# A change to a kernel

A Trainium2 kernel in raw Bass. Each change is traced through the code before it is run; then its result is given, and at the end why.

## The inputs

From the reference program:

~~~python
kernel_name = 'mk_adaln_d1_jaxref_r4_dd7f69'
_drawn_inputs = setup_inputs
def setup_inputs(seed: int=0):
    np.random.seed(seed)
    _w = jnp.asarray
    def _L0_attn_setup():
        import jax, jax.numpy as jnp
        import numpy as np
        BH = 32
        BW = 32
        key = jax.random.key(seed)
        k1, k2, k3, k4 = jax.random.split(key, 4)
        B, S, K, N = (2, 512, 1024, 1024)
        data = jax.random.normal(k1, (B, S, K), dtype=jnp.float32)
        weight = jax.random.normal(k2, (N, K), dtype=jnp.float32) * 0.02
        bias = jax.random.normal(k3, (N,), dtype=jnp.float32) * 0.02
        Nb, Kb = (N // BH, K // BW)
        block_on = jax.random.uniform(k4, (Nb, Kb)) < 0.3
        mask = jnp.repeat(jnp.repeat(block_on, BH, axis=0), BW, axis=1).astype(jnp.int32)
        return {'data': data, 'mask': mask, 'weight': weight, 'bias': bias}
    _L0_attn_in = _L0_attn_setup()
    def _L0_ffn_setup():
        import jax, jax.numpy as jnp
        import numpy as np
        D_MODEL = 1024
        D_FF = 2752
        def _dequant_matmul(x, w_int, s):
            w = w_int.astype(jnp.float32) * s
            return x @ w.T
        key = jax.random.key(seed)
        ks = jax.random.split(key, 7)
        x = jax.random.normal(ks[0], (4, 512, D_MODEL), dtype=jnp.float32)
        gate_w = jax.random.randint(ks[1], (D_FF, D_MODEL), -128, 128, dtype=jnp.int32)
        up_w = jax.random.randint(ks[2], (D_FF, D_MODEL), -128, 128, dtype=jnp.int32)
        down_w = jax.random.randint(ks[3], (D_MODEL, D_FF), -128, 128, dtype=jnp.int32)
        gate_s = jax.random.uniform(ks[4], (D_FF, 1), dtype=jnp.float32) * 0.01
        up_s = jax.random.uniform(ks[5], (D_FF, 1), dtype=jnp.float32) * 0.01
        down_s = jax.random.uniform(ks[6], (D_MODEL, 1), dtype=jnp.float32) * 0.01
        return {'x': x, 'gate_w': gate_w, 'gate_s': gate_s, 'up_w': up_w, 'up_s': up_s, 'down_w': down_w, 'down_s': down_s}
    _L0_ffn_in = _L0_ffn_setup()
    _L0_c = _w((lambda *s: np.random.randn(*s).astype(np.float32) * 0.05)(1, 1024))
    _L0_wmod = _w((lambda *s: np.random.randn(*s).astype(np.float32) * 0.05)(1024, 6 * 1024) * 1024 ** (-0.5))
    _d = {'L0_attn_data': _L0_attn_in['data'], 'L0_attn_mask': _L0_attn_in['mask'], 'L0_attn_weight': _L0_attn_in['weight'], 'L0_attn_bias': _L0_attn_in['bias'], 'L0_ffn_gate_w': _L0_ffn_in['gate_w'], 'L0_ffn_gate_s': _L0_ffn_in['gate_s'], 'L0_ffn_up_w': _L0_ffn_in['up_w'], 'L0_ffn_up_s': _L0_ffn_in['up_s'], 'L0_ffn_down_w': _L0_ffn_in['down_w'], 'L0_ffn_down_s': _L0_ffn_in['down_s'], 'L0_c': _L0_c, 'L0_wmod': _L0_wmod}
    _x0 = _d['L0_attn_data']
    _d['L0_attn_data'] = jax.random.normal(jax.random.fold_in(jax.random.key(seed), 1), (1, 2048, 1024), dtype=_x0.dtype)
    del _x0
    return _d
def setup_inputs(seed=0):
    import zlib
    import numpy as np
    out = dict(_drawn_inputs(seed))
    spreads = {}
    factors = {'L0_attn_bias': 7.937}
    for name, (base, spread) in spreads.items():
        noise = np.random.default_rng([zlib.crc32(name.encode()), seed]).standard_normal(out[name].shape)
        drawn = base * np.exp(spread * noise) if base else spread * noise
        out[name] = jnp.asarray(drawn.astype(out[name].dtype))
    for name, factor in factors.items():
        out[name] = (out[name] * factor).astype(out[name].dtype)
    return out
~~~

## The kernel

This version passes the check below. Parts that the changes do not touch are left out, as marked.

~~~python
from contextlib import ExitStack
import concourse.bass as bass
from concourse import mybir
F32 = mybir.dt.float32
F16 = mybir.dt.float16
I32 = mybir.dt.int32
ALU = mybir.AluOpType
ACT = mybir.ActivationFunctionType
AXX = mybir.AxisListType.X
P = 128
EPS = 1e-5
GATE_FLOOR = 0.25
def adaln_kernel(nc, data, mask, weight, bias, gate_w, gate_s, up_w, up_s, down_w, down_s, c_in, wmod, out):
    T, D = data.shape[1], data.shape[2]
    F = gate_w.shape[0]
    Q = 32
    A = P // Q
    KT = D // P
    KA = D // A
    NT = T // P
    H = 512
    FT = F // P
    FL = F - FT * P
    FA = FT * Q
    assert FL == P // 2 and FT % 2 == 1 and D == 2 * H and KA == KT * Q and NT == 16 and FT == 21
    NB = D // Q
    FC = 3
# ... lines 28 to 34 stand in the diff
    NC = 7
    HE = NC * 2 * H
    B11, B21, T1, B22, T3, T2, T4 = range(NC)
# ... lines 38 to 40 left out
    x1_d = nc.dram_tensor("x1_scratch", (NT, P, D), F32).ap()
# ... lines 42 to 52 left out
    with ExitStack() as ctx:
        ctx.enter_context(nc.allow_non_contiguous_dma(reason="the scales of the weights, once, 22 KB"))
        def sem(name):
            return ctx.enter_context(nc.semaphore(name))
        small = ctx.enter_context(nc.sbuf_tensor("small", [P, SMALL], F32))
        ident = ctx.enter_context(nc.sbuf_tensor("ident", [P, P], F32))[:, :]
        WORK = nc.sbuf_bytes_remaining // 64 * 64
        work = ctx.enter_context(nc.sbuf_tensor("work", [P, WORK // 4], F32))
        def at(o, nbytes, dt=F32):
            assert o % 4 == 0 and nbytes % 4 == 0 and o + nbytes <= WORK, (o, nbytes, WORK)
            v = work[:, o // 4:(o + nbytes) // 4]
            return v if dt == F32 else v.bitcast(dt)
# ... lines 65 to 67 left out
        O_BC0 = 0
        O_WC = O_BC0 + NJ * 2 * HE
# ... lines 70 to 72 left out
        O_X = O_GBS + 4 * D
# ... lines 74 to 90 left out
        xt = [at(o + 4 * D * k, 4 * D) for k in range(2)]
        o += 2 * 4 * D
        O_XG = o
        xg = [at(o + 4 * D * k, 4 * D) for k in range(2)]
        o += 2 * 4 * D
        O_X1 = o
        x1 = [at(o + 4 * D * k, 4 * D) for k in range(2)]
        o += 2 * 4 * D
        O_Z1 = o
        z1, z2 = at(o, 4 * D), at(o + 4 * D, 4 * D)
        o += 2 * 4 * D
        O_HF = o
        hf = [at(o + 4 * D * k, 4 * D) for k in range(2)]
        o += 2 * 4 * D
        tb = at(o, 4 * D)
        o += 4 * D
        O_GA = o
        ga, gab = at(o, 4 * D), at(o + 4 * D, 4 * D)
# ... lines 109 to 128 left out
        QL = 2 * NT - 1
        HQ = H // 2
# ... lines 131 to 134 left out
        PIECE = KT * H
        unit16 = [at(4 * PIECE * k, 4 * PIECE) for k in range(5)]
        late = at(O_X + 4 * KT * D + 2 * 4 * D, 4 * PIECE)
        mid = at(O_Z1 + 4 * D, 4 * PIECE)
        o = 5 * 4 * PIECE
        msum = at(o, 4 * NB * KT)
        o += 4 * NB * KT
# ... lines 142 to 153 stand in the diff
            assert used[0] <= SMALL
            return small[:, used[0] - n:used[0]]
        NF = FT + 1
        cvec = cols(KT)
        csil = cols(KT)
        colm = cols(4 * KT)
        sgs = cols(NF)
# ... lines 161 to 169 stand in the diff
        two = cols(1)
        share = cols(1)
        bmx = cols(4)
        bma = cols(4)
        b1, g1, p1, s1, i1, b2, u2, p2, s2, i2 = (cols(1) for _ in range(10))
        pA = ctx.enter_context(nc.psum_tensor("pA", [P, 4, H], F32))
        pB = ctx.enter_context(nc.psum_tensor("pB", [P, 4, H], F32))
# ... lines 177 to 182 left out
        rowp = [pB[:, 2:4, :].rearrange("p h n -> p (h n)"), pB[:, 2:4, :].rearrange("p h n -> p (h n)")]
# ... lines 184 to 190 left out
        scales_loaded = sem("scales_loaded")
        bias_loaded = sem("bias_loaded")
        down_s_loaded = sem("down_s_loaded")
        piece_loaded = [sem(f"piece_loaded{m}") for m in range(12)]
        row_summed = sem("row_summed")
# ... lines 196 to 203 stand in the diff
        w_loaded = [sem(f"w_loaded{r}") for r in range(KT)]
        mask_summed = sem("mask_summed")
        mask_total = sem("mask_total")
        mask_bits = sem("mask_bits")
        w_masked = [sem(f"w_masked{r}") for r in range(KT)]
        w_turned = sem("w_turned")
        wT_ready = sem("wT_ready")
        cols1_ready = sem("cols1_ready")
# ... lines 212 to 214 left out
        bounds_in = sem("bounds_in")
        bounds_out = sem("bounds_out")
        dve_step = sem("dve_step")
        pool_step = sem("pool_step")
        x_loaded = [sem(f"x_loaded{k}") for k in range(2)]
        mv_done = [sem(f"mv_done{k}") for k in range(2)]
        ve_done = [sem(f"ve_done{k}") for k in range(2)]
        rstd_done = [sem(f"rstd_done{k}") for k in range(2)]
        z_done = [sem(f"z_done{k}") for k in range(2)]
# ... lines 224 to 226 left out
        xg_ready = sem("xg_ready")
        attn_done = sem("attn_done")
        pair_free = sem("pair_free")
        x1_ready = sem("x1_ready")
        x1_stored = [sem(f"x1_stored{k}") for k in range(2)]
        hf_ready = sem("hf_ready")
        sums_ready = sem("sums_ready")
        hi_ready = sem("hi_ready")
        lo_ready = sem("lo_ready")
        stage_stored = sem("stage_stored")
# ... lines 237 to 263 left out
        scaled = sem("scaled")
        res_ready = sem("res_ready")
# ... lines 266 to 273 stand in the diff
        GROUPS += [(c, b) for c in range(SK, FT - SK) for b in range(2)]
        GROUPS += [(c, b) for b in range(2) for c in range(FT - SK, FT)]
        NG = len(GROUPS)
        TAIL_BEFORE = {GROUPS.index((FT - SK, 1)): 0, NG - 1: 1}
        NWC = 4
# ... lines 279 to 302 left out
            return n
        def trn_of(u):
# ... lines 305 to 325 stand in the diff
            eng.tensor_tensor(w, w, bits, ALU.mult).then_inc(w_masked[r], 1)
        def combos_of(t):
# ... lines 328 to 333 left out
        def _(sp):
            def load_x(t):
                sp.dma_start(xt[par(t)], x_v[t]).then_inc(x_loaded[par(t)], 16)
            def load_piece(m):
                if m in (4, 6):
                    sp.wait_ge(row_summed, m // 2 - 1)
                elif m in (5, 7):
# ... lines 341 to 352 stand in the diff
                kind, c, g = UNITS[u]
                s = u % 2
                if u >= 2:
                    sp.wait_ge(unit_turned, u - 1)
                for a in range(A):
                    rows = stg[s][Q * a:Q * (a + 1)]
                    if kind == "gu":
                        sp.dma_start(rows.rearrange("p (b k) -> p b k", b=A), gu_v[g][c, a]).then_inc(unit_loaded[s], 16)
# ... lines 361 to 375 left out
            load_piece(2)
            load_piece(3)
            for g in range(2):
                for r in range(4 * g, 4 * g + 4):
# ... lines 380 to 401 stand in the diff
            for u in range(EARLY, EARLY + 2):
                load_unit(u)
            sp.wait_ge(attn_done, NT)
# ... lines 405 to 407 left out
            sp.wait_ge(lo_ready, NT)
            sp.wait_ge(hi_ready, NT)
# ... lines 410 to 427 left out
            load_h2(0)
            sp.wait_ge(p3_done, NG)
            load_h2(1)
            load_h2(2)
            for k in range(2):
                sp.wait_ge(x1_stored[k], 16 * NT // 2)
            def load_x1(g):
                if g >= 4:
                    sp.wait_ge(res_stored[g % 4], 16 * (g // 4))
                sp.dma_start(io[g % 4], x1_d[g // 2, :, (g % 2) * H:(g % 2 + 1) * H]).then_inc(x1_loaded[g % 4], 16)
            for g in range(4):
                load_x1(g)
            for g in range(2 * NT):
# ... lines 441 to 463 left out
        def _(pool):
# ... lines 465 to 479 left out
            def link(*ins):
                for i in ins:
                    i.then_inc(pool_step, 1)
                steps[0] += len(ins)
# ... lines 484 to 492 stand in the diff
            rstd_of(0, 0)
# ... lines 494 to 523 stand in the diff
                pool.wait_ge(sums_ready, 4 * n + 1)
                pool.tensor_tensor(b12, b12, b11, ALU.subtract).then_inc(sums_ready, 1)
                pool.wait_ge(sums_ready, 4 * n + 2)
                pool.tensor_tensor(t2, b22, b12, ALU.subtract).then_inc(sums_ready, 1)
                pool.wait_ge(sums_ready, 4 * n + 3)
                pool.wait_ge(hi_ready, r)
                pool.wait_ge(lo_ready, r)
                pool.tensor_tensor(b21, b21, t2, ALU.subtract).then_inc(sums_ready, 1)
            def pair_sums(c):
                w = wc[c % NWC]
                pool.wait_ge(unit_cast, UNITS.index(("gu", c, 1)) + 1)
                pool.tensor_tensor(w[:, S1], w[:, S3], w[:, A22], ALU.add).then_inc(pool_sum, 1)
                pool.wait_ge(pool_sum, 3 * c + 1)
                pool.tensor_tensor(w[:, S2], w[:, S1], w[:, A11], ALU.subtract).then_inc(pool_sum, 1)
                pool.tensor_tensor(w[:, S3], w[:, A11], w[:, S3], ALU.subtract).then_inc(pool_sum, 1)
# ... lines 539 to 567 stand in the diff
                    pool.wait_ge(x1_ready, t + 1)
# ... lines 569 to 577 stand in the diff
                c, b = GROUPS[g]
# ... lines 579 to 613 left out
        def _(act):
# ... lines 615 to 627 stand in the diff
            act.wait_ge(acc_used, 2)
            act.activation(colm[:, 0:KT], colp[:, 0:KT], ACT.Copy).then_inc(cols1_ready, 1)
            act.activation(colm[:, KT:2 * KT], colp[:, KT:2 * KT], ACT.Copy, bias=1.0).then_inc(cols1_ready, 1)
            act.wait_ge(cols1_ready, 2)
            def shift_scale(dst, src, L):
                for c in range(KT):
                    last = act.activation(dst[:, c, :], src[:, c, :], ACT.Identity,
                                          scale=colm[:, (2 * L + 1) * KT + c:(2 * L + 1) * KT + c + 1],
                                          bias=colm[:, 2 * L * KT + c:2 * L * KT + c + 1])
                return last
            z1T_c = z1T.rearrange("p h (c t) -> p (h c) t", t=P)
            z2T_c = z2T.rearrange("p h (c t) -> p (h c) t", t=P)
# ... lines 640 to 650 left out
            for n in range(2 * KT):
                half, r = n % 2, TURNS[n // 2]
# ... lines 653 to 685 stand in the diff
                if kind == "gu":
                    if c == 0 and g == 0:
                        wait_summed(act, 11)
                    if c == NWC - 1 and g == 0:
                        for k in range(2):
                            act.wait_ge(x1_stored[k], 16 * NT // 2)
                        act.wait_ge(z_done[1], NT)
                    if c >= NWC and g == 0:
                        act.wait_ge(p3_done, last_group_of(c - NWC) + 1)
                    dst = wc[c % NWC][:, (A11, S3)[g]:(A11, S3)[g] + 2]
                    act.activation(dst.rearrange("p m c f -> p (m c f)"), trn_of(u), ACT.Copy).then_inc(unit_cast, 1)
                elif kind == "tail":
                    act.wait_ge(p3_done, last_group_of(c - NWC) + 1)
                    act.activation(wc[c % NWC][:, 0:2].rearrange("p m c f -> p (m c f)"), trn_of(u), ACT.Copy)\
                       .then_inc(unit_cast, 1)
                else:
                    if dn_index[u]:
                        act.wait_ge(down_stored, 16 * dn_index[u])
                    if kind == "dn":
                        act.activation(dcast[:, 0:CF * P], trn_of(u)[:, 0:CF * P], ACT.Copy).then_inc(unit_cast, 1)
# ... lines 706 to 736 stand in the diff
            def take(dst, src):
                return act.activation(dst, src, ACT.Copy)
            def hi_of(g, half):
# ... lines 740 to 742 left out
                act.activation(h2o[g % 2][half][:, 0], up[half].rearrange("p (j t) -> p j t", j=NJ), ACT.Copy,
                               scale=1.0 / LO).then_inc((hi1_ready, hi2_ready)[half], 1)
            def silu_of(g, half):
                c, _ = GROUPS[g]
# ... lines 747 to 749 left out
            def tail_of(blk, half):
# ... lines 751 to 756 left out
                ps = tail_bank[half]
# ... lines 758 to 811 left out
        def _(pe):
            def transpose(L, t):
                z, dst, taken = ((z1, z1T, hT1_ready), (z2, z2T, hf_ready))[L]
                zc = z.rearrange("p (c k) -> p c k", c=KT)
                pe.wait_ge(z_done[L], t + 1)
                if t >= 1:
                    pe.wait_ge(taken, t)
                for c in range(KT):
                    last = pe.transpose(dst[:, c // 4, (c % 4) * P:(c % 4 + 1) * P], zc[:, c], ident)
                last.then_inc(t_done[L], 1)
            def attend(t, h, ks=range(KT)):
                if h == 0:
                    pe.wait_ge(hT1_ready, t + 1)
                    if t in (2, 3):
                        pe.wait_ge(evacuated, t - 1)
                    elif t >= 4:
                        pe.wait_ge(pair_free, t - 3)
                for c in ks:
                    last = pe.matmul(pA[:, 2 * par(t) + h, :], hT1[par(t)][:, c, :], wT[:, c, h * H:(h + 1) * H],
                                     start=(c == 0), stop=(c == KT - 1))
                if h == 1 and c == KT - 1:
                    last.then_inc(attn_done, 1)
# ... lines 834 to 844 left out
            def gate_row(v, dst):
                for h in range(2):
                    wait_summed(pe, 2 * v + h)
                for h in range(2):
                    last = pe.matmul(dst[:, h * H:(h + 1) * H], two.to_broadcast([P, P]), acc[v][:, h * H:(h + 1) * H],
                                     start=True, stop=True)
                last.then_inc(acc_used, 1)
# ... lines 852 to 857 left out
            def row_sum(v):
                pe.wait_ge(piece_loaded[2 * v], 16)
                w = mp[2 * v].rearrange("p (t n) -> p t n", t=KT)
                for t in range(KT):
                    last = pe.matmul(rowsum[v], csil[:, t:t + 1].to_broadcast([P, P]), w[:, t],
                                     start=(t == 0), stop=(t == KT - 1))
                last.then_inc(row_summed, 1)
            def turn_rows(n):
                r = TURNS[n]
                pe.wait_ge(w_masked[r], 1)
                for half in range(2):
                    if n:
                        pe.wait_ge(wT_ready, 2 * n + half - 1)
                    for c in range(4):
                        d = 4 * half + c
                        last = pe.transpose(turned[half][:, P * c:P * (c + 1)], wst[r][:, P * d:P * (d + 1)], ident)
                    last.then_inc(w_turned, 1)
# ... lines 875 to 883 left out
            for n in range(4):
# ... lines 885 to 901 stand in the diff
                if t <= LAST - 1:
# ... lines 903 to 913 stand in the diff
                    attend(t, 1)
                if t == 4:
# ... lines 916 to 923 stand in the diff
                    for c in range(KT // 2):
                        for s in range(2):
                            begin = first and i == 0 and c == 0 and s == 0
                            last = pe.matmul(ps, w[:, m, c], bc[b][:, mv_, s, c], start=begin,
                                             stop=(i == n - 1 and c == KT // 2 - 1 and s == 1), skip_group_check=True)
                last.then_inc(done, 1)
# ... lines 930 to 1021 left out
        def _(dve):
            steps = [0]
            def link(*ins):
                for i in ins:
                    i.then_inc(dve_step, 1)
                steps[0] += len(ins)
                dve.wait_ge(dve_step, steps[0])
            def stats(L, t, src):
# ... lines 1030 to 1045 stand in the diff
            def norm1(t):
                stats1(t)
# ... lines 1048 to 1062 stand in the diff
                dve.wait_ge(evacuated, t + 1)
                link(dve.tensor_tensor(x1[t], x1[t], ga, ALU.mult))
                finish(t)
            def turn_unit(u):
# ... lines 1067 to 1070 left out
                if kind in ("gu", "tail"):
                    if u == EARLY + 1:
                        dve.wait_ge(t_done[0], NT)
                    dve.transpose(trn_of(u).rearrange("p (c b i) -> p c b i", c=KT, b=A),
                                  s.rearrange("p (b c i) -> p c b i", b=A, c=KT)).then_inc(unit_turned, 1)
                elif kind == "dn":
                    n = A * CF * Q
                    dve.transpose(trn_of(u)[:, 0:n].rearrange("p (c b i) -> p c b i", c=CF, b=A),
                                  s[:, 0:n].rearrange("p (b c i) -> p c b i", b=A, c=CF)).then_inc(unit_turned, 1)
                else:
# ... lines 1081 to 1096 stand in the diff
                link(dve.tensor_scalar(dst.bitcast(I32), src.bitcast(I32), 0x7FFFFFFF, None, ALU.bitwise_and))
                link(dve.scalar_tensor_tensor(out=dst, in0=dst, scalar=2 * GATE_FLOOR, in1=tmp_row,
                                              op0=ALU.max, op1=ALU.mult))
            def sum_half(v, h):
                m = 2 * v + h
                dve.wait_ge(piece_loaded[m], 16)
                if v == 2:
                    dve.wait_ge(acc_used, 1)
                if v == 3:
                    dve.wait_ge(w_turned, KT)
# ... lines 1107 to 1120 stand in the diff
                    dve.tensor_reduce(msum[:, NB * r:NB * (r + 1)], mst[r].rearrange("p (b i) -> p b i", i=Q), AXX, ALU.add)\
                       .then_inc(mask_summed, 1)
                dve.wait_ge(mask_total, g + 1)
                dve.tensor_scalar(msum[:, 4 * NB * g:4 * NB * (g + 1)], sump[g], 0.0, None, ALU.is_gt)\
                   .then_inc(mask_bits, 1)
                dve.wait_ge(mask_bits, g + 1)
# ... lines 1127 to 1130 left out
            norm1(0)
            dve.wait_ge(silu_c_done, 1)
            sum_half(0, 1)
# ... lines 1134 to 1143 stand in the diff
                dve.wait_ge(bias_loaded, 16)
                dve.tensor_tensor(gab, gab, ga, ALU.mult).then_inc(ga_ready, 1)
                dve.wait_ge(ga_ready, 1)
            s_b, one_cb = colm[:, 2 * KT:3 * KT], colm[:, 3 * KT:4 * KT]
            def bound_of(k, v):
                m = mag[:, 0:v.shape[1]]
                link(dve.scalar_tensor_tensor(out=m, in0=v, scalar=-1.0, in1=v, op0=ALU.mult, op1=ALU.max))
                dve.tensor_reduce(bmx[:, k:k + 1], m, AXX, ALU.max).then_inc(bounds_in, 1)
                dve.wait_ge(bounds_in, (k + 2) % 4 + 1)
# ... lines 1153 to 1159 left out
            def scales():
# ... lines 1161 to 1176 left out
                dve.tensor_scalar(one_cb, one_cb, s1, None, ALU.mult).then_inc(cols2_ready, 1)
                dve.tensor_scalar(s_b, s_b, s1, None, ALU.mult).then_inc(cols2_ready, 1)
            def gate_b():
                dve.wait_ge(acc_used, 6)
                clamp_gate(gbs, gb_sign, rowp[1])
# ... lines 1182 to 1228 stand in the diff
            def hi_plus(dst, ps, snap):
                return dve.tensor_tensor(dst, ps, snap, ALU.add)
            def times(g, half):
                c, _ = GROUPS[g]
                dve.wait_ge((silu1_ready, silu2_ready)[half], g + 1)
                dve.wait_ge((up1_ready, up2_ready)[half], g + 1)
                dve.scalar_tensor_tensor(out=up[half], in0=up[half], scalar=sus[:, c:c + 1], in1=gate[half],
                                         op0=ALU.mult, op1=ALU.mult).then_inc((prod1_ready, prod2_ready)[half], 1)
# ... lines 1237 to 1243 left out
            def tail_of(blk, half):
                n = 2 * blk + half
                lo_h, up_h = slice(0, FL), slice(FL, P)
                ps = tail_bank[half]
# ... lines 1248 to 1343 left out
~~~

## The check

Each version is built for the chip and then run in the instruction-level simulator with its race detector on. The run must end, and the outputs must be finite and agree with the reference within bounds. A version can fail by a data race, a semaphore race, a deadlock, NaN or inf, wrong values, a read of memory that it has not written, or a refusal by the build. The simulator fills memory that was never written with NaN and refuses most reads of bytes that still belong to an earlier tile.

## Change 1, to the kernel above

~~~diff
--- before.py
+++ after.py
@@ -28,7 +28,7 @@
     CF = FT // FC
     LO = 2048.0
     W_MAX = 128.0
-    SMALL = 208
+    SMALL = 224
     LAST = NT - 1
     NBLK = 2
     NJ = 4
@@ -142,12 +142,17 @@
         assert o + 2 * 4 * D <= O_GBS and O_X + 4 * KT * D + 2 * 4 * D + 4 * PIECE == O_R2
         mst = [b_[:, D * k:D * (k + 1)].bitcast(I32) for b_ in (late, unit16[4]) for k in range(4)]
         wst = [mid[:, D * k:D * (k + 1)] for k in range(4)] + [ga, gab] + [at(o + 4 * D * k, 4 * D) for k in range(2)]
-        mp = [unit16[k] for k in (0, 1, 2, 3, 0, 1, 2, 3, 4, 0)] + [at(O_WC, 4 * PIECE)] * 2
+        mp = [unit16[k] for k in (0, 1, 2, 3, 0, 1, 2, 3, 4, 0, 1)] + [at(O_WC, 4 * PIECE)]
         o = O_GA + 2 * 4 * D
         acc_a = at(o, 4 * D)
         blk1 = at(o + 4 * D, 4 * P)
         assert 4 * D <= 2 * D + 4 * H and 4 * P <= 2 * H
         acc = [acc_a, gbs, acc_a, hf[0], acc_a, gbs]
+        x1_late = [late[:, D * k:D * (k + 1)] for k in range(4)]
+        o = O_BC0 + 3 * 2 * HE
+        hf_late = [at(o + 4 * D * k, 4 * D) for k in range(2)]
+        tb_late = at(o + 2 * 4 * D, 4 * D)
+        assert 3 * 4 * D <= 2 * HE
         used = [0]
         def cols(n):
             used[0] += n
@@ -161,9 +166,9 @@
         sus = cols(NF)
         mag = cols(NF)
         bnst = [cols(12) for _ in range(2)]
-        mv = [[cols(2)] * 2, [cols(2), cols(2)]]
+        mv = [[cols(2)] * 6, [cols(2) for _ in range(6)]]
         ve = [cols(1) for _ in range(2)]
-        rstd = [[cols(1)] * 2, [cols(1), cols(1)]]
+        rstd = [[cols(1)] * 6, [cols(1) for _ in range(6)]]
         mhalf = cols(1)
         eps = cols(1)
         one = cols(1)
@@ -196,8 +201,6 @@
         row_copied = sem("row_copied")
         evacuated = sem("evacuated")
         dve_summed = sem("dve_summed")
-        pool_summed = sem("pool_summed")
-        piece_scaled = sem("piece_scaled")
         acc_used = sem("acc_used")
         cols2_copied = sem("cols2_copied")
         m_loaded = [sem(f"m_loaded{r}") for r in range(KT)]
@@ -266,8 +269,7 @@
         x1_loaded = [sem(f"x1_loaded{k}") for k in range(4)]
         res_stored = [sem(f"res_stored{k}") for k in range(4)]
         last_stored = sem("last_stored")
-        DVE_SUMMED = {1: 1, 3: 2, 4: 3, 5: 4, 6: 6, 8: 8, 10: 9, 11: 10}
-        POOL_SUMMED = {7: 2, 9: 4}
+        SUMMED = [1, 3, 4, 5, 6, 7, 8, 9, 10, 11]
         TURNS = [0, 2, 1, 3, 4, 6, 5, 7]
         SK = 3
         GROUPS = [(c, b) for b in range(2) for c in range(SK)]
@@ -305,21 +307,24 @@
             return trn_b if u >= EARLY and u % 2 else trn_a
         dn_index = {u: n for n, u in enumerate(w for w in range(NUNIT) if UNITS[w][0] in ("dn", "dnl"))}
         TAIL_UNIT = [k[0] for k in UNITS].index("tail")
+        MID = {3: 0, 6: 1, 7: 3, 8: 5, 9: 6, **{t: t - 2 for t in range(10, NT + 1)}}
+        END = {6: 2, 7: 4, 9: 7}
+        SUMS_AT = {6: 1, 7: 3, 8: 5, 10: 7, **{t: t - 2 for t in range(11, LAST + 1, 2)}}
         NCONST = 13
         block = ctx.enter_context(nc.Block())
         def par(t):
             return t % 2
-        def halves_of(v, h, src):
-            if v in (0, 1, 2, 5):
-                return [(acc[v][:, h * H:(h + 1) * H], src)]
-            by_tile = acc[v].rearrange("p (c a i) -> p a c i", c=KT, a=A)
-            return [(by_tile[:, 2 * h + k], src[:, k * KA:(k + 1) * KA].rearrange("p (c i) -> p c i", c=KT))
-                    for k in range(A // 2)]
+        def place(t):
+            return t if t < 6 else t % 2
+        def x1_of(t):
+            return x1_late[t - 2] if 2 <= t < 6 else x1[t % 2]
+        def hf_of(r):
+            return hf_late if r in (2, 3) else hf
+        def tb_of(r):
+            return tb_late if r in (2, 3) else tb
         def wait_summed(eng, m):
-            if m in DVE_SUMMED:
-                eng.wait_ge(dve_summed, DVE_SUMMED[m])
-            else:
-                eng.wait_ge(pool_summed, POOL_SUMMED[m])
+            n = SUMMED.index(m) + 1
+            eng.wait_ge(dve_summed, n + sum(1 for k in SUMMED[:n] if 6 <= k < 10))
         def mask_rows(eng, r):
             w = wst[r].rearrange("p (b i) -> p b i", i=Q)
             bits = msum[:, NB * r:NB * (r + 1)].rearrange("p (b o) -> p b o", o=1).to_broadcast([P, NB, Q])
@@ -341,12 +346,10 @@
                     wait_summed(sp, m - 4)
                 elif m == 8:
                     sp.wait_ge(mask_summed, KT)
-                elif m == 9:
-                    wait_summed(sp, 4)
-                elif m == 10:
-                    sp.wait_ge(acc_used, 5)
+                elif m in (9, 10):
+                    wait_summed(sp, m - 5)
                 elif m == 11:
-                    wait_summed(sp, 10)
+                    wait_summed(sp, 8)
                 dst = mp[m].rearrange("p (t n) -> p t n", t=KT)
                 sp.dma_start(dst, mod_v[:, :, m * H:(m + 1) * H]).then_inc(piece_loaded[m], 16)
             def load_unit(u):
@@ -380,22 +383,32 @@
                     sp.dma_start(mst[r], m_v[r]).then_inc(m_loaded[r], 16)
                 for r in TURNS[4 * g:4 * g + 4]:
                     sp.dma_start(wst[r], w_v[r]).then_inc(w_loaded[r], 16)
+                if g == 0:
+                    load_piece(4)
+                    load_piece(5)
             for i in range(2):
                 sp.wait_ge(x_copied, i + 1)
                 sp.wait_ge(z_done[0], i + 1)
                 load_x(i + 2)
-            load_piece(4)
-            load_piece(5)
-            for m in range(6, 10):
-                load_piece(m)
+            load_piece(6)
+            load_piece(7)
+            sp.wait_ge(w_turned, 2 * KT)
+            sp.dma_start(gab, bias.rearrange("(o n) -> o n", o=1).to_broadcast([P, D])).then_inc(bias_loaded, 16)
+            load_piece(8)
+            load_piece(9)
+            for s_in, s_col, r in ((gate_s, sgs, 0), (up_s, sus, P // 2)):
+                for a in range(A):
+                    src = s_in[FA * a:FA * (a + 1), :].rearrange("(c i) o -> i (c o)", i=Q)
+                    sp.dma_start(s_col[Q * a:Q * (a + 1), 0:FT], src).then_inc(scales_loaded, 16)
+                sp.dma_start(s_col[r:r + FL, FT:NF], s_in[FT * P:F, :]).then_inc(scales_loaded, 16)
             for t in range(1, NT + 1):
                 if t <= LAST - 3:
                     sp.wait_ge(z_done[0], t + 2)
                     sp.wait_ge(xg_ready, t + 2)
                     load_x(t + 3)
+                if t == 2:
+                    load_piece(10)
                 if t == 5:
-                    load_piece(10)
-                if t == 7:
                     load_piece(11)
                 if 8 <= t < 8 + EARLY:
                     load_unit(t - 8)
@@ -484,9 +497,9 @@
                 pool.wait_ge(pool_step, steps[0])
             def rstd_of(L, n):
                 pool.wait_ge(mv_done[L], n + 1)
-                pool.tensor_tensor(ve[L], mv[L][par(n)][:, 1:2], eps, ALU.add).then_inc(ve_done[L], 1)
+                pool.tensor_tensor(ve[L], mv[L][place(n)][:, 1:2], eps, ALU.add).then_inc(ve_done[L], 1)
                 pool.wait_ge(ve_done[L], n + 1)
-                pool.tensor_tensor(rstd[L][par(n)], ve[L], mhalf, ALU.pow).then_inc(rstd_done[L], 1)
+                pool.tensor_tensor(rstd[L][place(n)], ve[L], mhalf, ALU.pow).then_inc(rstd_done[L], 1)
             def add_bias(t):
                 pool.wait_ge(x_loaded[par(t)], 16 * (t // 2) + 16)
                 pool.tensor_tensor(xg[par(t)], xt[par(t)], gab, ALU.add).then_inc(xg_ready, 1)
@@ -494,30 +507,18 @@
             pool.tensor_copy(xg[0], xt[0]).then_inc(x_copied, 1)
             rstd_of(0, 1)
             pool.tensor_copy(xg[1], xt[1]).then_inc(x_copied, 1)
-            def sum_right(v):
-                pool.wait_ge(piece_scaled, v - 2)
-                if v == 3:
-                    pool.wait_ge(w_turned, KT)
-                if v == 4:
-                    pool.wait_ge(acc_used, 3)
-                w = mp[2 * v + 1].rearrange("p (t n) -> p t n", t=KT)
-                n = KT // 2
-                while n > 1:
-                    link(pool.tensor_tensor(w[:, 0:n], w[:, 0:n], w[:, n:2 * n], ALU.add))
-                    n //= 2
-                for (dst, a), (_, b) in zip(halves_of(v, 1, w[:, 0]), halves_of(v, 1, w[:, 1])):
-                    pool.tensor_tensor(dst, a, b, ALU.add).then_inc(pool_summed, 1)
             for n in range(2, KT, 4):
                 pool.wait_ge(mask_bits, n // 4 + 1)
                 pool.wait_ge(w_loaded[TURNS[n]], 16)
                 mask_rows(pool, TURNS[n])
             def sums(r):
                 n = r // 2
-                b11, b21 = hf[0][:, 0:H], hf[0][:, H:2 * H]
-                b12, b22 = hf[1][:, 0:H], hf[1][:, H:2 * H]
-                t3, t2 = tb[:, 0:H], tb[:, H:2 * H]
+                hf0, hf1 = hf_of(r)
+                b11, b21 = hf0[:, 0:H], hf0[:, H:2 * H]
+                b12, b22 = hf1[:, 0:H], hf1[:, H:2 * H]
+                t3, t2 = tb_of(r)[:, 0:H], tb_of(r)[:, H:2 * H]
                 pool.wait_ge(hf_ready, r + 1)
-                if r > 1:
+                if r > 3:
                     pool.wait_ge(lo_ready, r - 1)
                     pool.wait_ge(hi_ready, r - 1)
                 pool.tensor_tensor(t3, b22, b12, ALU.subtract).then_inc(sums_ready, 1)
@@ -539,29 +540,23 @@
                 pool.wait_ge(pool_sum, 3 * c + 3)
                 pool.tensor_tensor(w[:, S4], w[:, A12], w[:, S2], ALU.subtract).then_inc(pair_ready, 1)
             rstd_of(0, 2)
-            rstd_of(0, 3)
             for t in range(NT + 1):
+                if t == 5:
+                    pool.wait_ge(bounds_in, 4)
+                    pool.partition_all_reduce(bma, bmx, P, bass.bass_isa.ReduceOp.max).then_inc(bounds_out, 1)
                 if 3 <= t <= LAST - 2:
                     rstd_of(0, t + 2)
                 if t in (12, 14):
                     pool.wait_ge(lo_ready, t - 2)
                     pool.wait_ge(hi_ready, t - 2)
                     pool.dma_start(bc_d[(t - 12) // 2], stage.rearrange("p m s e -> p (m s e)")).then_inc(stage_stored, 16)
-                if t == 3:
-                    sum_right(3)
-                    sum_right(4)
-                if t == 4:
-                    pool.wait_ge(bounds_in, 4)
-                    pool.partition_all_reduce(bma, bmx, P, bass.bass_isa.ReduceOp.max).then_inc(bounds_out, 1)
                 if t == 0:
                     pool.wait_ge(ga_ready, 1)
                     pool.wait_ge(x_copied, 2)
                     for i in range(2):
                         pool.tensor_tensor(xg[i], xg[i], gab, ALU.add).then_inc(xg_ready, 1)
-                if t in (5, 6):
-                    sums(2 * t - 9)
-                elif t >= 7 and t % 2 == 1:
-                    sums(t - 2)
+                if t in SUMS_AT:
+                    sums(SUMS_AT[t])
                 if t <= LAST:
                     rstd_of(1, t)
                 if t <= LAST:
@@ -569,9 +564,9 @@
                 if t <= LAST - 2:
                     add_bias(t + 2)
                 if t <= LAST:
-                    pool.dma_start(x1_d[t], x1[par(t)]).then_inc(x1_stored[par(t)], 16)
-                if t == 1:
-                    rstd_of(0, 4)
+                    pool.dma_start(x1_d[t], x1_of(t)).then_inc(x1_stored[par(t)], 16)
+                if t in (0, 1):
+                    rstd_of(0, t + 3)
                 if t in (12, 14, 15):
                     pair_sums((12, 14, 15).index(t))
             def store_h2(g, half):
@@ -615,13 +610,6 @@
             act.wait_ge(consts_set, NCONST)
             act.wait_ge(c_loaded, 16)
             act.activation(csil, cvec, ACT.Silu).then_inc(silu_c_done, 1)
-            def scale_right(v):
-                m = 2 * v + 1
-                act.wait_ge(piece_loaded[m], 16)
-                w = mp[m].rearrange("p (t n) -> p t n", t=KT)
-                for t in range(KT):
-                    last = act.activation(w[:, t], w[:, t], ACT.Copy, scale=csil[:, t:t + 1])
-                last.then_inc(piece_scaled, 1)
             for v in range(2):
                 act.wait_ge(row_summed, v + 1)
                 act.activation(acc[v][:, 0:H], rowsum[v], ACT.Copy).then_inc(row_copied, 1)
@@ -653,33 +641,35 @@
                 act.wait_ge(w_turned, n + 1)
                 act.activation(wT[:, 4 * half:4 * half + 4, P * r:P * (r + 1)],
                                turned[half].rearrange("p (c n) -> p c n", n=P), ACT.Copy).then_inc(wT_ready, 1)
-            def load_scales():
-                act.dma_start(gab, bias.rearrange("(o n) -> o n", o=1).to_broadcast([P, D])).then_inc(bias_loaded, 16)
-                for s_in, s_col, r in ((gate_s, sgs, 0), (up_s, sus, P // 2)):
-                    for a in range(A):
-                        src = s_in[FA * a:FA * (a + 1), :].rearrange("(c i) o -> i (c o)", i=Q)
-                        act.dma_start(s_col[Q * a:Q * (a + 1), 0:FT], src).then_inc(scales_loaded, 16)
-                    act.dma_start(s_col[r:r + FL, FT:NF], s_in[FT * P:F, :]).then_inc(scales_loaded, 16)
             def second_input(r):
                 act.wait_ge(t_done[1], r + 1)
-                if r >= 2:
+                if r in (4, 5):
+                    act.wait_ge(lo_ready, 2)
+                elif r >= 6:
                     act.wait_ge(lo_ready, r if r % 2 == 0 else r - 1)
-                shift_scale(hf[par(r)].rearrange("p (c t) -> p c t", c=KT), z2T_c, 1).then_inc(hf_ready, 1)
+                shift_scale(hf_of(r)[par(r)].rearrange("p (c t) -> p c t", c=KT), z2T_c, 1).then_inc(hf_ready, 1)
             def hi_part(r):
                 dst = combos_of(r)
+                hf0, hf1 = hf_of(r)
+                if r == 2:
+                    wait_summed(act, 10)
+                if r == 8:
+                    act.wait_ge(z_done[1], 6)
+                    for k in range(2):
+                        act.wait_ge(x1_stored[k], 16 * 3)
                 if r % 2 == 0:
                     act.wait_ge(hf_ready, r + 1)
                     if r in (10, 12):
                         act.wait_ge(stage_stored, 16 * (r - 8) // 2)
                     if r == 14:
                         act.wait_ge(attn_done, NT)
-                    act.activation(dst[:, B11:B21 + 1, 0], hf[0].rearrange("p (m e) -> p m e", m=2), ACT.Copy)\
+                    act.activation(dst[:, B11:B21 + 1, 0], hf0.rearrange("p (m e) -> p m e", m=2), ACT.Copy)\
                        .then_inc(hi_ready, 1)
                 else:
                     act.wait_ge(sums_ready, 4 * (r // 2) + 4)
-                    act.activation(dst[:, T1:B22 + 1, 0], hf[1].rearrange("p (m e) -> p m e", m=2), ACT.Copy)
-                    act.activation(dst[:, T3:T2 + 1, 0], tb.rearrange("p (m e) -> p m e", m=2), ACT.Copy)
-                    act.activation(dst[:, T4, 0], hf[0][:, H:2 * H], ACT.Copy).then_inc(hi_ready, 1)
+                    act.activation(dst[:, T1:B22 + 1, 0], hf1.rearrange("p (m e) -> p m e", m=2), ACT.Copy)
+                    act.activation(dst[:, T3:T2 + 1, 0], tb_of(r).rearrange("p (m e) -> p m e", m=2), ACT.Copy)
+                    act.activation(dst[:, T4, 0], hf0[:, H:2 * H], ACT.Copy).then_inc(hi_ready, 1)
             def cast_unit(u):
                 kind, c, g = UNITS[u]
                 act.wait_ge(unit_turned, u + 1)
@@ -706,31 +696,36 @@
                     else:
                         act.activation(dcast[0:FL, :], trn_of(u)[0:FL, :], ACT.Copy)
                         act.activation(dcast[FL:P, :], trn_of(u)[FL:P, :], ACT.Copy, scale=1.0 / LO).then_inc(unit_cast, 1)
-            load_scales()
             evacuate(0)
             turn_out(2)
             evacuate(1)
             for t in range(2, NT + 1):
-                if 7 <= t <= LAST and t != 13:
+                if 11 <= t <= LAST and t != 13:
                     hi_part(t - 3)
                 if t <= LAST - 1:
                     turn_out(t + 1)
                 if t == 13:
                     hi_part(t - 3)
-                if t == 2:
-                    scale_right(3)
-                    scale_right(4)
-                if t == 4:
+                if t == 5:
                     act.wait_ge(cols2_ready, 2)
-                    wait_summed(act, 9)
                     second_input(0)
-                if t in (5, 6):
-                    r = 2 * (t - 5)
+                    hi_part(0)
+                if t in (6, 7):
+                    r = 2 * t - 11
+                    second_input(r)
+                    second_input(r + 1)
                     hi_part(r)
-                    second_input(r + 1)
                     hi_part(r + 1)
-                    second_input(r + 2)
-                if 7 <= t <= LAST:
+                if t == 8:
+                    second_input(5)
+                    hi_part(5)
+                if t == 9:
+                    second_input(6)
+                    hi_part(6)
+                    second_input(7)
+                if t == 10:
+                    hi_part(7)
+                if 10 <= t <= LAST:
                     second_input(t - 2)
                 if 9 <= t < 9 + EARLY:
                     cast_unit(t - 9)
@@ -885,17 +880,18 @@
                 turn_rows(n)
             pe.wait_ge(wT_ready, KT)
             attend(0, 0)
+            attend(1, 0, range(0, 4))
             mask_total_of(1)
-            attend(1, 0, range(0, 4))
-            turn_rows(4)
             attend(1, 0, range(4, KT))
-            for n in range(5, KT):
+            pe.wait_ge(mask_bits, 2)
+            pe.wait_ge(cols1_ready, 2)
+            gate_row(2, rowp[0])
+            for n in range(4, KT):
                 turn_rows(n)
             pe.wait_ge(wT_ready, 2 * KT)
             attend(0, 1)
             transpose(0, 2)
             attend(1, 1)
-            gate_row(2, rowp[0])
             for t in range(2, NT + 1):
                 if t <= LAST:
                     attend(t, 0)
@@ -903,11 +899,8 @@
                     transpose(0, t + 1)
                 if t == 3:
                     pe.wait_ge(ga_ready, 1)
-                    transpose(1, 0)
-                if t in (5, 6):
-                    transpose(1, 2 * t - 9)
-                elif t >= 7:
-                    transpose(1, t - 2)
+                if t in MID:
+                    transpose(1, MID[t])
                 if t == 5:
                     pe.wait_ge(cols2_copied, 1)
                 if t <= LAST:
@@ -916,8 +909,8 @@
                     pe.wait_ge(pair_free, 2)
                     for v in (3, 4):
                         columns(v, colp2[:, KT * (v - 3):KT * (v - 2)])
-                if t in (5, 6):
-                    transpose(1, 2 * t - 8)
+                if t in END:
+                    transpose(1, END[t])
             def product(ps, b, w, terms, first, done):
                 n = len(terms)
                 for i, (m, mv_) in enumerate(terms):
@@ -1030,16 +1023,16 @@
                 for h in range(2):
                     dve.bn_stats(bnst[L][:, 6 * h:6 * h + 6], src[:, h * H:(h + 1) * H])
                 dve.drain()
-                dve.bn_aggr(mv[L][par(t)], bnst[L]).then_inc(mv_done[L], 1)
+                dve.bn_aggr(mv[L][place(t)], bnst[L]).then_inc(mv_done[L], 1)
             def normalise(L, t):
-                z, src = ((z1, xt[par(t)]), (z2, x1[par(t)]))[L]
+                z, src = ((z1, xt[par(t)]), (z2, x1_of(t)))[L]
                 dve.wait_ge(rstd_done[L], t + 1)
                 if t >= 1:
                     dve.wait_ge(t_done[L], t)
                 if L:
                     z = z.rearrange("p (c a i) -> p a c i", c=KT, a=A)
                     src = src.rearrange("p (a c i) -> p a c i", c=KT, a=A)
-                dve.tensor_scalar(z, src, mv[L][par(t)][:, 0:1], rstd[L][par(t)], ALU.subtract, ALU.mult).then_inc(z_done[L], 1)
+                dve.tensor_scalar(z, src, mv[L][place(t)][:, 0:1], rstd[L][place(t)], ALU.subtract, ALU.mult).then_inc(z_done[L], 1)
             def stats1(t):
                 dve.wait_ge(x_loaded[par(t)], 16 * (t // 2) + 16)
                 stats(0, t, xt[par(t)])
@@ -1048,15 +1041,17 @@
                 normalise(0, t)
             def finish(t):
                 dve.wait_ge(xg_ready, t + 1)
-                dve.tensor_tensor(x1[par(t)], x1[par(t)], xg[par(t)], ALU.add).then_inc(x1_ready, 1)
+                dve.tensor_tensor(x1_of(t), x1_of(t), xg[par(t)], ALU.add).then_inc(x1_ready, 1)
                 dve.wait_ge(x1_ready, t + 1)
-                stats(1, t, x1[par(t)])
+                stats(1, t, x1_of(t))
             def residual(t):
                 dve.wait_ge(attn_done, t + 1)
-                dve.wait_ge(x1_stored[par(t)], 16 * (t // 2))
-                dve.wait_ge(z_done[1], t - 1)
+                if t >= 6:
+                    before = t - 6 if t < 8 else t - 2
+                    dve.wait_ge(x1_stored[par(t)], 16 * (before // 2 + 1))
+                    dve.wait_ge(z_done[1], before + 1)
                 ps = pA[:, 2 * par(t):2 * par(t) + 2, :].rearrange("p h n -> p (h n)")
-                dve.tensor_tensor(x1[par(t)], ps, ga, ALU.mult).then_inc(pair_free, 1)
+                dve.tensor_tensor(x1_of(t), ps, ga, ALU.mult).then_inc(pair_free, 1)
                 dve.wait_ge(pair_free, t - 1)
                 finish(t)
             def residual_of_evacuated(t):
@@ -1081,16 +1076,17 @@
                     dve.transpose(trn_of(u), s).then_inc(unit_turned, 1)
             def lo_part(r):
                 dst = combos_of(r)
+                hf0, hf1 = hf_of(r)
                 dve.wait_ge(hi_ready, r + 1)
                 if r % 2 == 0:
-                    dve.tensor_tensor(dst[:, B11:B21 + 1, 1], hf[0].rearrange("p (m e) -> p m e", m=2),
+                    dve.tensor_tensor(dst[:, B11:B21 + 1, 1], hf0.rearrange("p (m e) -> p m e", m=2),
                                       dst[:, B11:B21 + 1, 0], ALU.subtract).then_inc(lo_ready, 1)
                 else:
-                    dve.tensor_tensor(dst[:, T1:B22 + 1, 1], hf[1].rearrange("p (m e) -> p m e", m=2),
+                    dve.tensor_tensor(dst[:, T1:B22 + 1, 1], hf1.rearrange("p (m e) -> p m e", m=2),
                                       dst[:, T1:B22 + 1, 0], ALU.subtract)
-                    dve.tensor_tensor(dst[:, T3:T2 + 1, 1], tb.rearrange("p (m e) -> p m e", m=2),
+                    dve.tensor_tensor(dst[:, T3:T2 + 1, 1], tb_of(r).rearrange("p (m e) -> p m e", m=2),
                                       dst[:, T3:T2 + 1, 0], ALU.subtract)
-                    dve.tensor_tensor(dst[:, T4, 1], hf[0][:, H:2 * H], dst[:, T4, 0], ALU.subtract)\
+                    dve.tensor_tensor(dst[:, T4, 1], hf0[:, H:2 * H], dst[:, T4, 0], ALU.subtract)\
                        .then_inc(lo_ready, 1)
             def clamp_gate(dst, tmp_row, src):
                 link(dve.tensor_scalar(tmp_row, src, 0.0, -0.5, ALU.is_ge, ALU.add))
@@ -1107,14 +1103,20 @@
                 if v == 4:
                     dve.wait_ge(acc_used, 3)
                 w = mp[m].rearrange("p (t n) -> p t n", t=KT)
-                link(*[dve.tensor_scalar(dst, src, csil[:, 0:1], None, ALU.mult) for dst, src in halves_of(v, h, w[:, 0])])
-                for t in range(1, KT):
-                    sums = [dve.scalar_tensor_tensor(out=dst, in0=src, scalar=csil[:, t:t + 1], in1=dst,
-                                                     op0=ALU.mult, op1=ALU.add) for dst, src in halves_of(v, h, w[:, t])]
-                    if t < KT - 1:
-                        link(*sums)
-                for i in sums:
-                    i.then_inc(dve_summed, 1)
+                moved = v in (3, 4)
+                dst = w[:, 0] if moved else acc[v][:, h * H:(h + 1) * H]
+                link(dve.tensor_scalar(dst, w[:, 0], csil[:, 0:1], None, ALU.mult))
+                for t in range(1, KT - 1):
+                    link(dve.scalar_tensor_tensor(out=dst, in0=w[:, t], scalar=csil[:, t:t + 1], in1=dst,
+                                                  op0=ALU.mult, op1=ALU.add))
+                parts = [(dst, w[:, KT - 1], dst)]
+                if moved:
+                    by_tile = acc[v].rearrange("p (c a i) -> p a c i", c=KT, a=A)
+                    parts = [(by_tile[:, 2 * h + k],) + tuple(s[:, k * KA:(k + 1) * KA].rearrange("p (c i) -> p c i", c=KT)
+                                                              for s in (w[:, KT - 1], dst)) for k in range(2)]
+                for out_, last_row, so_far in parts:
+                    dve.scalar_tensor_tensor(out=out_, in0=last_row, scalar=csil[:, KT - 1:KT], in1=so_far,
+                                             op0=ALU.mult, op1=ALU.add).then_inc(dve_summed, 1)
             def mask_rows_of(g):
                 for r in range(4 * g, 4 * g + 4):
                     dve.wait_ge(m_loaded[r], 16)
@@ -1134,10 +1136,10 @@
             norm1(1)
             sum_half(1, 1)
             mask_rows_of(0)
+            for h in range(2):
+                sum_half(2, h)
             mask_rows_of(1)
             norm1(2)
-            for h in range(2):
-                sum_half(2, h)
             def gate_a():
                 dve.wait_ge(acc_used, 3)
                 clamp_gate(ga, tb, rowp[0])
@@ -1182,47 +1184,49 @@
                 dve.wait_ge(down_s_loaded, 16)
                 dve.scalar_tensor_tensor(out=gbs, in0=gbs, scalar=i2, in1=down_s_row,
                                          op0=ALU.mult, op1=ALU.mult).then_inc(gb_ready, 1)
-            norm1(3)
             gate_a()
+            sum_half(3, 0)
             residual_of_evacuated(0)
             normalise(1, 0)
+            norm1(3)
             residual_of_evacuated(1)
             norm1(4)
             dve.wait_ge(scales_loaded, 16 * 2 * (A + 1))
             bound_of(2, sgs)
             bound_of(3, sus)
+            sum_half(3, 1)
             residual(2)
             norm1(5)
-            sum_half(3, 0)
             normalise(1, 1)
             sum_half(4, 0)
             residual(3)
-            stats1(6)
+            sum_half(4, 1)
+            norm1(6)
+            residual(4)
             cols2()
-            normalise(0, 6)
+            norm1(7)
             scales()
-            for t in range(4, NT + 1):
-                if 5 <= t <= LAST - 2:
+            residual(5)
+            sum_half(5, 0)
+            for t in range(6, NT + 1):
+                if t <= LAST - 2:
                     norm1(t + 2)
-                if t == 5:
-                    lo_part(0)
-                    lo_part(1)
-                if t == 6:
-                    lo_part(2)
-                if 7 <= t <= LAST:
+                if t in (6, 7, 8):
+                    lo_part(2 * t - 12)
+                if t == 10:
+                    lo_part(6)
+                    lo_part(7)
+                if 11 <= t <= LAST:
                     lo_part(t - 3)
-                if t < 7:
-                    normalise(1, t - 2)
-                elif t <= LAST:
-                    normalise(1, t - 1)
+                if t in MID and t > 3 and t <= LAST:
+                    normalise(1, MID[t] + 1)
                 if t <= LAST:
                     residual(t)
-                if t == 6:
-                    lo_part(3)
-                    normalise(1, 5)
-                if t == 7:
-                    sum_half(5, 0)
-                if t == 8:
+                if t in END:
+                    normalise(1, END[t] + 1)
+                if t in (6, 7, 8):
+                    lo_part(2 * t - 11)
+                if t == 9:
                     sum_half(5, 1)
                 if 9 <= t < 9 + EARLY:
                     turn_unit(t - 9)
~~~

### Trace

1. The diff, in order.
 - `SMALL` goes from 208 to 224.
 - `mp` puts piece 10 in `unit16[1]`. `x1_late`, `hf_late` and `tb_late` are new aliases.
 - `mv` and `rstd` of L=1 get six places.
 - `pool_summed` and `piece_scaled` go, and `SUMMED` replaces the two tables.
 - `MID`, `END` and `SUMS_AT` set the order of norm-2 work. `place`, `x1_of`, `hf_of` and `tb_of` choose buffers.
 - SP: pieces 4 and 5 move earlier, bias and scales move from ACT to SP, and pieces 10 and 11 load at t=2 and t=5.
 - Pool: `sum_right` goes, the bounds reduce moves to t=5, and the x1 store reads `x1_of(t)`.
 - ACT: `scale_right` goes, `hi_part` gets new waits, and the schedule changes.
 - PE: `gate_row(2)` moves before `turn_rows(4..7)`, and the transposes follow `MID`/`END`.
 - DVE: `residual` gets new waits, `sum_half` is rewritten, and the schedule changes.

2. Small columns. `[cols(2)] * 6` is one allocation (2 columns) and the list of six takes 12, so 14 against 6 before. `rstd` takes 7 against 3. Growth is 12 and the limit grew by 16. Closed.

3. Are `mv[1]` and `rstd[1]` reused too early? Tiles 6 and 7 take places 0 and 1, whose readers `normalise(1, 0)` and `normalise(1, 1)` stand earlier on DVE, and `residual(6)` and `residual(7)` wait `z_done[1] >= 1` and `>= 2` before the places are written again. Tile 8 takes place 0. `normalise(1, 6)` runs at t=8 through `MID[8]+1`, before `residual(8)`, which also waits `z_done[1] >= 7`. Closed.

4. `wait_summed` counts. m=1,3,4,5 give 1,2,3,4. m=6 gives 5+1=6, since a moved half makes two increments. m=9 gives 8+4=12, m=10 gives 13, m=11 gives 14. DVE runs the halves in that order. The moved path accumulates in `w[:, 0]` and links each step. Its last terms write `acc[v]` by tile. Closed.

5. Piece buffers in bytes. `HE` is 7168, so `O_WC` is 57344. Piece 11 covers 57344 to 73728, over pieces 7 (49152 up) and 8 (65536 up). `wait_summed(sp, 8)` implies 7 as well. Piece 10 overwrites piece 5 after `wait_summed(sp, 5)`. Bias enters `gab`, also `wst[5]`, after `w_turned >= 16`. Closed.

6. `hf_late` and `tb_late` cover 43008 to 55296, over pieces 6 and 7. ACT first writes `hf_late` at t=6, after `cols2_ready`, which follows the v=3,4 sums; Pool writes `tb_late` in `sums(3)`, after `hf_ready` 4. If pair 3 of the combos lies there, as the offset suggests (`combos_of` is left out), `second_input(6)` first waits `lo_ready >= 6`. `hi_part(2)` waits for sum 10 before writing over piece 10. Closed as far as printed.

7. Does the early `gate_row(2, rowp[0])` hit banks in use? It now waits `mask_bits >= 2` and `cols1_ready >= 2`. DVE reaches `mask_bits` 2 after `sum_half(2, h)`, whose pieces are loaded within g=0. The placement of `turned` and `sump` is left out, so nothing follows from it.

8. Is there a cycle?
 - Start: Pool's `rstd_of(0,3)` at t=0 follows `rstd_of(1,0)`, and DVE runs `residual_of_evacuated(0)` before `norm1(3)`.
 - t=5: Pool's reduce needs `bounds_in` 4, and `cols2()` precedes `norm1(7)`, whose rstd follows the reduce.
 - t=6: PE does transpose(1,1), needing `hf_ready` 1 from ACT at t=5, and later transpose(1,2), needing `hf_ready` 2 and `z_done[1]` 3. DVE's `normalise(1,2)` needs `t_done[1]` 2. Pool's `sums(1)` needs `lo_part(0)`, issued earlier in that DVE trip.
 - t=7: `second_input(4)` needs `lo_ready` 2, supplied by `lo_part(1)`.
 - t=9: `normalise(1,8)` needs `t_done[1]` 8, hence `hf_ready` 7 from `second_input(6)`.
 - t=10: ACT's `hi_part(7)` needs `sums(7)`, which needs `lo_part(6)`, placed before `lo_part(7)`.
 - Last: `MID[16]` is 14 on PE, and DVE's `normalise(1,14)` comes at t=15. No cycle appears.

9. The x1 stores. Pool issues `pool.dma_start(x1_d[t], x1_of(t)).then_inc(x1_stored[par(t)], 16)` for every tile. Previously `residual(t)` waited `x1_stored[par(t)] >= 16 * (t // 2)` before writing tile t. So tile 2 could not be produced until store 0 was complete, and only one store per semaphore was in flight. The new wait stands under `if t >= 6`. Tiles 2 to 5 live in `x1_late`, so their data needs no wait. Is the count still sound?

10. By hand for even tiles. Store 0 is issued after `x1_ready` 1. `residual(2)` no longer waits, so Pool may issue store 2 after `x1_ready` 3. `residual(4)` does not wait either, and store 4 follows. Pool never waits on `x1_stored` between them in the printed loop. All three add 16 to `x1_stored[0]`. At t=6 `before` is 0 and DVE waits `x1_stored[0] >= 16`, then writes `x1[0]`, the source of store 0. Odd tiles are alike: stores 1, 3 and 5 feed `x1_stored[1]`, and `residual(7)` waits for 16 before overwriting `x1[1]`.

11. Does queue order make 16 mean store 0? The Trainium skill on DMA says that a transfer completes through up to 16 engines which finish independently, and that two transfers in flight sharing a semaphore can let a wait for the first pass on the second's increments. It asks for one semaphore per in-flight slot. Another order could come from DVE's own progress, but `residual(2)` to `residual(5)`, `normalise(1,0)` and `sum_half` wait on nothing that follows the completion of store 0. `xg_ready` and `rstd_done` come from Pool compute instructions, which do not wait for its DMAs. The threshold of 16 can therefore be met by increments of stores 2 and 4.

12. The other waits. `residual(8)` waits `>= 64`, the total of stores 0, 2, 4 and 6, all that can be issued then, so it is exact. `hi_part(8)` waits `>= 48` with store 6 perhaps issued. However, ACT has already passed `t_done[1] >= 9`, which follows `residual(8)` and `residual(9)` and their waits of 64. That one is covered by another chain. Only the waits of 16 in `residual(6)` and `residual(7)` are ambiguous.

13. Weighing. Buffers, counts and schedule close on the printed lines. The remaining fault is structural on every schedule: a partial-count wait on a semaphore with up to three DMAs unordered against it. Its consequence would be an overwrite of `x1[0]` under store 0, though in time store 0 is probably long finished, so values would be right. The forecast is that the detector reports the semaphore wait at `residual(6)`. What doubt remains is whether it accepts one queue's increments as ordered.

Verdict before the run: it fails with a semaphore race (chance of passing: 27 in 100).

### Result

The version failed with a data race.

~~~text
RaceCondition: Single-core race (core 0)
WRITE(work) without proper synchronization with prior op READ(work) which is PE instruction #101, but this WRITE is only synchronized with PE instructions through #100.
Prior Instruction I-3144 :  PE Matmult wait:S[wT_ready]>=7 out=[dt.float32@pA_set+512:[[2048, 128], [1, 128]]] in=[dt.float32@ident_set:[[128, 128], [1, 128]], dt.float32@work_set+49408:[[52848, 128], [1, 128]]] start_tensor_calc=True stop_tensor_calc=True is_transpose=True tile_size=(128, 128) tile_position=(0, 0) 
Current Instruction I-8133 : DVE TensorScalarPtr wait:S[dve_step]>=29 out=[dt.int32@work_set+49408:[[52848, 128], [1, 1024]]] in=[dt.int32@pB_set+1024:[[2048, 128], [1, 1024]], 2147483647] op0=AluOpType.bitwise_and reverse0=False op1=AluOpType.bypass reverse1=False apply_transpose=False is_tensor_scalar_addr=False is_scalar_tensor_tensor=False is_tensor_tensor_scan=False negate_second_output=False  update:S[dve_step]++1
~~~

## Trying a fix

The message sets a DVE write at `work_set+49408`, 1024 wide, from `pB_set+1024`, against PE's transpose of 128 columns there. The write is `clamp_gate(ga, tb, rowp[0])`. The transpose waits for `wT_ready` 7 = 2*4+0-1: `turn_rows(4)`, half 0, row block `TURNS[4]` = 4, and `wst[4]` is `ga`. `gate_a` waits only for `acc_used` 3. The change moved `gate_row(2, rowp[0])` ahead of `turn_rows(4)`, so that count no longer covers its reads. `gate_a` must wait for ten `w_turned` increments, two for each of five turns; delaying `gate_row` would undo the new order. `gab` already waits for 16, and `tb` is `wst[3]`, turned earlier. The other lost ordering, steps 9 to 11, needs Pool to finish each x1 store before the next on its semaphore.

~~~diff
--- before.py
+++ after.py
@@ -565,4 +565,6 @@
                     add_bias(t + 2)
                 if t <= LAST:
+                    if t >= 2:
+                        pool.wait_ge(x1_stored[par(t)], 16 * (t // 2))
                     pool.dma_start(x1_d[t], x1_of(t)).then_inc(x1_stored[par(t)], 16)
                 if t in (0, 1):
@@ -1143,4 +1145,5 @@
             def gate_a():
                 dve.wait_ge(acc_used, 3)
+                dve.wait_ge(w_turned, KT + 2)
                 clamp_gate(ga, tb, rowp[0])
                 dve.wait_ge(bias_loaded, 16)
~~~

Count 10 follows both halves of `turn_rows(4)`, and later increments come from PE after it. Those turns need masks and evacuations, none of which waits for `gate_a`, so no cycle should arise. The Pool wait depends only on stores already issued and makes the counts 16 and 48 exact. The remaining risk is another reuse hidden by the first message, mostly in left-out PSUM placements or the late buffers. Chance of passing: 77 in 100.

The patched version passed the check.

The patched version passed, so the two waits together satisfy the check; it was not run on a chip. No run tested either hunk alone. The wait for ten `w_turned` increments cures the reported race. With the Pool wait, a count of 16 or 48 can be reached only when the first one or three stores of that parity are complete. Increments of later stores are ordered after the counted ones, so they are safe. Pool gives up overlap between stores of one parity; a semaphore per late slot would keep it.

## Why change 1 failed

The wait in `gate_a` covers only PE instructions up to the last matmul of `gate_row(2, rowp[0])`, and the transposes of `ga` now come after it. Before the change all `turn_rows` preceded that call. The rule comes from the message, and the architecture page of the Trainium skill agrees: unsynchronised access to one memory is a hazard.

On a chip. A chip could transpose gate values into `wT`; whether it would on a given run is not run.

The trace in hindsight. Step 7 failed. It noted `gate_row(2, rowp[0])` moving ahead of the turns, but asked only about banks and inputs. It never asked what DVE's wait for `acc_used` 3 still ordered. `norm1(3)` had also stood before `gate_a`, and its `t_done[0]` >= 3 followed the turns through `transpose(0, 2)`. The diff removed both protections. The `wst` list and the wait in `gate_a` are printed and show it.

Step 5 checked `gab`, "also `wst[5]`", but not its neighbour `ga`, `wst[4]`. The bias wait comes after the clamp, so it cannot help.

Steps 9 to 11 describe a real ambiguity: `x1_stored[0]` >= 16 with stores 0, 2 and 4 possibly in flight. Within one ring a later store's increment comes after store 0's reads there, but nothing is ordered across engines, so one engine's increment for store 2 can stand in for another engine's unfinished share of store 0. The DMA page supports it. The patched version closes it in Pool, but no message named it, and whether the checker would report it was not run. Step 13 wrongly ranked it first, and its claim that buffers and schedule close on the printed lines was false, because the reuse of `ga` was open. The recounted sums in steps 2, 4 and 12 hold.

To carry over. When a producer such as `gate_row` moves earlier in its queue, list every wait on its semaphore and what the old position ordered besides its own result. Check every alias of the buffer then written, here `ga` as `wst[4]`.
